# Linear attention with layer norm, conditional scale-shift, SiLU output projection and residual

A Trainium2 kernel in raw Bass, and a series of changes to it. Each change is traced through the code, then its result is given.

For each of two batches the kernel first walks four 512-token chunks: `x_in` is normalised into `z`, transposed, and multiplied into keys and queries, while the masked key exponentials, taken against a running maximum, accumulate `g_acc`. It then turns `g_acc` into the block matrix `att`, and for each chunk forms `y`, normalises it, applies the scale and shift derived from `cond`, a SiLU, the output projection and the residual held in `res`. The sync queue loads and stores, the tensor queue transposes and multiplies into eight PSUM banks, the scalar queue evaluates activations and PSUM copies, the vector queue does statistics and sums, and the GPSIMD queue computes low-order remainders. Most buffers and banks are single or two-slot and are reused throughout. Only semaphores with running counts order one queue against another.

## The inputs

The reference program's inputs, by name, type and shape:

~~~text
x: float32 [2, 2048, 512]
cond_2048: float32 [2, 1024]
mask_BxSx1_fk1: float32 [2, 2048, 1]
L0_cond_ln_w: float32 [512]
L0_cond_ln_b: float32 [512]
L0_cond_Wq: float32 [512, 512]
L0_cond_bq: float32 [512]
L0_cond_Wk: float32 [512, 512]
L0_cond_bk: float32 [512]
L0_cond_Wv: float32 [512, 512]
L0_cond_bv: float32 [512]
L0_cond_W_emb: float32 [1024, 1024]
L0_cond_b_emb: float32 [1024]
L0_cond_ln2_w: float32 [512]
L0_cond_ln2_b: float32 [512]
L0_cond_W_out: float32 [512, 512]
L0_cond_b_out: float32 [512]
~~~

## The kernel

This version passes the check below. Parts that the changes do not touch are left out, as marked.

~~~python
from contextlib import ExitStack
import concourse.bass as bass
from concourse import mybir
F32 = mybir.dt.float32
F32R = mybir.dt.float32r
U32 = mybir.dt.uint32
I32 = mybir.dt.int32
ALU = mybir.AluOpType
ACT = mybir.ActivationFunctionType
AX_X = mybir.AxisListType.X
P = 128
EPS = 1e-5
MASK_PENALTY = 1e6
RSQRT_SEED = 0x5F3759DF
LEAST = 3.0e38
STAT_STEPS = 20
def cond_linear_attention(nc, x, cond, mask, ln_w, ln_b, wq, bq, wk, bk, wv, bv, w_emb, b_emb,
                          ln2_w, ln2_b, w_out, b_out, out):
    B, S, D = x.shape
    TE = cond.shape[1]
    DH = 64
    NB = D // P
    C = 4 * P
    NT = C // P
    NC = S // C
    NTE = TE // P
    H = D // DH
    YW = P + 2
    YS = 2 * P
    assert NT == 4 and NB == 4 and H == 8 and B == 2 and NC == 4 and NTE == 8
    x_tok = x.rearrange("b (n p) d -> p (b n) d", p=P)
    out_tok = out.rearrange("b (n p) d -> p (b n) d", p=P)
    mask_row = mask.rearrange("b s o -> o (b s)")
    LNW, LNB, BK, LN2W, LN2B, BEMB = 0, NB, 2 * NB, 3 * NB, 4 * NB, 5 * NB
    COND = BEMB + 2 * NB
    ROWS = COND + B * NTE
    FIRST = BK
    with ExitStack() as ctx:
        def sb(name, shape, dt=F32):
            return ctx.enter_context(nc.sbuf_tensor(name, shape, dt))
        def sem(name):
            return ctx.enter_context(nc.semaphore(name))
        ps = ctx.enter_context(nc.psum_tensor("ps", [P, 8, 512], F32))
        A, BB = 0, 4
# ... lines 45 to 49 left out
        ident = sb("ident", [P, P])
        ln_rows = sb("ln_rows", [FIRST, P])
        vec_rows = sb("vec_rows", [ROWS - FIRST, P])
        cols = sb("cols", [P, ROWS])
        semb = sb("semb", [P, NTE, B])
        semb_t = sb("semb_t", [P, B * NTE])
# ... lines 56 to 75 left out
        def stat_tiles(n):
            return {"raw": sb(n + "_raw", [P, NT, 6]), "mv": sb(n + "_mv", [P, NT, 2]),
                    "v": sb(n + "_v", [P, NT]), "bits": sb(n + "_bits", [P, NT], U32),
                    "y": sb(n + "_y", [P, NT], I32), "a": sb(n + "_a", [P, NT]),
                    "b": sb(n + "_b", [P, NT]), "r": sb(n + "_r", [P, NT]),
                    "shift": sb(n + "_shift", [P, NT])}
# ... lines 82 to 86 left out
        def eqT(g):
            return g_acc[:] if g == NC + 1 else z[:]
# ... lines 89 to 94 left out
        NW = len(wemb)
        emb_rows = g_acc[0:B, 0:2, :].rearrange("b k d -> b (k d)")
        wk_raw, wq_raw, wv_raw, wo_raw = g_acc[:], ekTm[:], wv_sc[:], res[:]
        bk_rows = qs[:, 0, :]
        ones = eq[:, 0, 0:P]
        lnb_wide = qs[:, 1, :].rearrange("p (c d) -> p c d", c=NB)
        names = """ln_in vec_in wk_in wq_in wv_in wo_in bias_in ident0 ident_ok ones_ok vec_ps cols_ok
            lnb_ok bias_ps bk_row_ok bk_ps bk_ok bq_ok wk_hi_ok wq_hi_ok wv_ok wo_hi_ok wk_lo_ok wq_lo_ok wo_lo_ok
            sig_ok semb_step semb_ok emb_ps emb_ok embT_ps embc_ok ab_step att0
            x_ok mask_ok pen_ok penb_ok xstat x_norm z_ok zT_ps zT_hi_ok zT_lo_ok z_hi_ok z_lo_ok
            k_ps k_max k_nmax k_exp k_masked k_shift k_saved k_alpha zs_step
            ek_ps ek_hi_ok ek_lo_ok g_ps g_ok q_ps q_sum q_max q_shift q_exp reset_ok
            rz_ok gT_ps gT_ok att_ps att_step
            eqT_ps eqT_ok y_ps y_rec y_ok ystat y_norm yn_ok ynT_ps u_ok th_ok h_ok h_hi_ok h_lo_ok
            o_ps o_ok res_b""".split()
        s = {n: sem(n) for n in names}
# ... lines 111 to 113 left out
        def blk(t, n):
            return t[:, n * P:(n + 1) * P]
        block = ctx.enter_context(nc.Block())
        @block.sync
        def _(sp):
            def load_x(i):
                sp.dma_start(x_in[:], x_tok[:, bass.ts(i, NT), :]).then_inc(s["x_ok"], 16)
            def load_mask(i):
                sp.dma_start(mrow[:], mask_row[0:1, bass.ts(i, C)].broadcast_to([P, C])).then_inc(s["mask_ok"], 16)
            def load_res(g, t):
                sp.dma_start(res[:, t, :], x_tok[:, NT * g + t, :]).then_inc(res_in[t], 16)
            def load_wemb(first, end):
                for n in range(first, end):
                    h, t = n // NTE, n % NTE
                    sp.dma_start(wemb[n % NW], w_emb[t * P:(t + 1) * P, h * D:(h + 1) * D]).then_inc(wemb_in[n], 16)
            def next_x(i):
                sp.wait_ge(s["z_ok"], NT * i + NT)
                load_x(i + 1)
            def next_mask(i):
                sp.wait_ge(s["k_masked"], NB * i + NB)
                load_mask(i + 1)
            for v, at in ((ln_w, LNW), (ln_b, LNB)):
                sp.dma_start(ln_rows[at:at + NB, :], v.rearrange("(c p) -> c p", p=P)).then_inc(s["ln_in"], 16)
            for v, at in ((bk, BK), (ln2_w, LN2W), (ln2_b, LN2B), (b_emb, BEMB)):
                n = v.shape[0] // P
                sp.dma_start(vec_rows[at - FIRST:at - FIRST + n, :], v.rearrange("(c p) -> c p", p=P)).then_inc(s["vec_in"], 16)
            sp.dma_start(vec_rows[COND - FIRST:, :], cond.rearrange("b (t p) -> (b t) p", p=P)).then_inc(s["vec_in"], 16)
            load_mask(0)
            for v, to in ((bq, bq_all), (bv, bv_all), (b_out, bo_all)):
                sp.dma_start(to[:], v.rearrange("(o d) -> o d", o=1).broadcast_to([P, D])).then_inc(s["bias_in"], 16)
            sp.dma_start(wo_raw, w_out.rearrange("(c p) n -> p c n", p=P)).then_inc(s["wo_in"], 16)
            for b in range(B):
                i0 = b * NC
                if b == 0:
                    next_x(0)
                next_mask(i0)
                with sp.Fori(1, NC - 1) as c:
                    next_x(i0 + c)
                    next_mask(i0 + c)
                if b == 0:
                    sp.wait_ge(s["k_masked"], NB * NC)
                    sp.wait_ge(s["z_ok"], NT * NC)
                    load_mask(NC)
                    load_wemb(0, NW)
                    sp.wait_ge(s["emb_ps"], 1)
                    load_wemb(NW, 2 * NTE)
                sp.wait_ge(s["att_ps"], b + 1)
                for t in range(NT):
                    load_res(i0, t)
                for g in range(i0, i0 + NC):
                    for t in range(NT):
                        sp.wait_ge(s["o_ok"], NT * g + t + 1)
                        sp.dma_start(out_tok[:, NT * g + t, :], res[:, t, :]).then_inc(stored[t], 16)
                        if g + 1 < i0 + NC:
                            if t:
                                sp.wait_ge(stored[t - 1], 16 * g + 16)
                                load_res(g + 1, t - 1)
                    if g + 1 < i0 + NC:
                        sp.wait_ge(stored[NT - 1], 16 * g + 16)
                        load_res(g + 1, NT - 1)
                    if g == i0 and b + 1 < B:
                        sp.wait_ge(s["ynT_ps"], NB * (g + 2))
                        load_x(i0 + NC)
                    if g == i0 + 2 and b + 1 < B:
                        next_x(i0 + NC)
            for t in range(NT):
                sp.wait_ge(stored[t], 16 * B * NC)
        @block.scalar
        def _(act):
            def copy(o, i, done, scale=1.0):
                act.activation(o, i, ACT.Copy, scale=scale).then_inc(s[done], 1)
            def ln_weight(f):
                return cols[:, LNW + f:LNW + f + 1]
            act.dma_start(x_in[:], x_tok[:, 0:NT, :]).then_inc(s["x_ok"], 16)
            for w, raw, done in ((wk, wk_raw, "wk_in"), (wq, wq_raw, "wq_in"), (wv, wv_raw, "wv_in")):
                act.dma_start(raw, w.rearrange("(c p) n -> p c n", p=P)).then_inc(s[done], 16)
            def normalise_x(i, z_read=False):
                act.wait_ge(s["x_norm"], i + 1)
                if z_read:
                    act.wait_ge(s["z_hi_ok"], NT * i)
                for t in range(NT):
                    if z_read:
                        act.wait_ge(s["z_lo_ok"], NT * (i - 1) + t + 1)
                    act.activation(z[:, t, :], x_in[:, t, :], ACT.Identity, bias=xst["shift"][:, t:t + 1],
                                   scale=xst["r"][:, t:t + 1]).then_inc(s["z_ok"], 1)
            def zT_high(i, bank):
                for f in range(NB):
                    act.wait_ge(s["zT_ps"], NB * i + f + 1)
                    copy(zT_hi[:, f, :], ps[:, bank + f, :], "zT_hi_ok")
            def z_high(i):
                for t in range(NT):
                    act.wait_ge(s["z_ok"], NT * i + t + 1)
                    copy(z_hi[:, t, :], z[:, t, :], "z_hi_ok")
            def k_phase(i):
                def pen_with_bias(j):
                    if j < 2:
                        act.wait_ge(s["pen_ok"], i + 1)
                    else:
                        act.wait_ge(s["k_max"], NB * i + j - 1)
                    act.activation(pen_bias[:, j % 2, :], pen[:], ACT.Identity,
                                   bias=cols[:, BK + j:BK + j + 1]).then_inc(s["penb_ok"], 1)
                def exp_k(j):
                    act.wait_ge(s["k_nmax"], NB * i + j + 1)
                    if j >= 2:
                        act.wait_ge(s["k_masked"], NB * i + j - 1)
                    act.activation(ekT[:, j % 2, :], kT[:, j % 2, :], ACT.Exp, bias=nmax[:, j:j + 1],
                                   accum_out=zs_new[:, 0, j:j + 1]).then_inc(s["k_exp"], 1)
# ... lines 221 to 227 left out
                exp_k(3)
            def exp_q(i, c, t):
                act.wait_ge(s["q_shift"], NT * i + t + 1)
                to = eq[:, c * NT + t, :] if isinstance(c, int) else \
                    eq[:, bass.ds(c * NT + t, 1), :].rearrange("p o d -> p (o d)")
                act.activation(to, qs[:, t % 2, :], ACT.Exp).then_inc(s["q_exp"], 1)
            def ek_high(i):
                for t in range(NT):
                    act.wait_ge(s["ek_ps"], NT * i + t + 1)
                    copy(ek_hi[:, t, :], ps[:, A + t, :], "ek_hi_ok")
            def phase1(i, c, first, last):
# ... lines 239 to 247 left out
                act.activation(alpha[:], dmax[:], ACT.Exp).then_inc(s["k_alpha"], 1)
                exp_q(i, c, 0)
                if last:
                    ek_high(i)
                    exp_q(i, c, 1)
                else:
                    if not first:
                        normalise_x(i + 1, z_read=True)
                    exp_q(i, c, 1)
                    exp_q(i, c, 2)
                    zT_high(i + 1, BB)
                    exp_q(i, c, 3)
                    ek_high(i)
            def turn_q(g):
                for j in range(NB):
                    act.wait_ge(s["eqT_ps"], NB * g + j + 1)
                    copy(eqT(g)[:, j, :], ps[:, BB + j, :], "eqT_ok")
            def normalise_y(g):
                act.wait_ge(s["y_norm"], g + 1)
                for t in range(NT):
                    y_t = y[g % NC][:, t, :]
                    act.activation(y_t, y_t, ACT.Identity, bias=yst[g % 2]["shift"][:, t:t + 1],
                                   scale=yst[g % 2]["r"][:, t:t + 1]).then_inc(s["yn_ok"], 1)
            def scale_shift(b, g):
                act.wait_ge(s["ab_step"], 3 * B)
                for f in range(NB):
                    act.wait_ge(s["ynT_ps"], NB * g + f + 1)
                    act.activation(u[f], ps[:, BB + f, :], ACT.Identity, bias=ab[:, b, 1, f:f + 1],
                                   scale=ab[:, b, 0, f:f + 1]).then_inc(s["u_ok"], 1)
                for f in range(NB):
                    act.wait_ge(s["u_ok"], NB * g + f + 1)
                    if g:
                        act.wait_ge(s["h_lo_ok"], NB * (g - 1) + f + 1)
                    act.activation(th[f], u[f], ACT.Tanh, scale=0.5).then_inc(s["th_ok"], 1)
            def h_high(g):
                for f in range(NB):
                    act.wait_ge(s["h_ok"], NB * g + f + 1)
                    copy(hT[g % 2][0][:, f, :], th[f], "h_hi_ok")
            act.wait_ge(s["cols_ok"], 1)
            act.wait_ge(s["wk_in"], 16)
            for f in range(NB):
# ... lines 289 to 295 left out
            for b in range(B):
                i0 = b * NC
                phase1(i0, 0, True, False)
                if b == 0:
                    act.activation(semb_t[:], cols[:, COND:ROWS], ACT.Tanh, scale=0.5).then_inc(s["sig_ok"], 1)
                    act.wait_ge(s["wo_in"], 16)
                    for f in range(NB):
                        copy(wo_hi[:, f, :], wo_raw[:, f, :], "wo_hi_ok", 0.5)
                    act.wait_ge(s["bias_ps"], 3)
                    for f in range(NB):
                        copy(wv_sc[:, f, :], wv_raw[:, f, :], "wv_ok", ln_weight(f))
                with act.Fori(1, NC - 1) as c:
                    phase1(i0 + c, c, False, False)
                phase1(i0 + NC - 1, NC - 1, False, True)
                act.wait_ge(s["z_hi_ok"], NT * (i0 + NC))
                act.wait_ge(s["z_lo_ok"], NT * (i0 + NC))
                turn_q(i0)
                act.wait_ge(s["wo_lo_ok"], NB)
                if b:
                    for t in range(NT):
                        act.wait_ge(stored[t], 16 * i0)
                for f in range(NB):
                    act.wait_ge(s["gT_ps"], NB * b + f + 1)
                    copy(gT[:, f, :], ps[:, BB + f, :], "gT_ok")
                exp_q(i0 + NC - 1, NC - 1, 2)
                exp_q(i0 + NC - 1, NC - 1, 3)
                if b == 0:
                    act.wait_ge(s["y_ps"], NT * (i0 + 1))
                turn_q(i0 + 1)
                normalise_y(i0)
                act.wait_ge(s["y_ps"], NT * (i0 + 2))
                turn_q(i0 + 2)
                scale_shift(b, i0)
                normalise_y(i0 + 1)
                act.wait_ge(s["y_ps"], NT * (i0 + 3))
                turn_q(i0 + 3)
                h_high(i0)
                for g in range(i0 + 1, i0 + NC):
                    scale_shift(b, g)
                    if g + 1 < i0 + NC:
                        normalise_y(g + 1)
                    elif b + 1 < B:
                        act.wait_ge(s["y_ps"], NT * (i0 + NC))
                        normalise_x(i0 + NC)
                    h_high(g)
                if b + 1 < B:
                    zT_high(i0 + NC, A)
                    act.wait_ge(s["o_ps"], NT * (i0 + NC))
        @block.gpsimd
        def _(pool):
            pool.memset(ident[:], 0.0).then_inc(s["ident0"], 1)
            pool.wait_ge(s["ident0"], 1)
            pool.affine_select(out=ident[:], in_=ident[:], compare_op=ALU.not_equal, fill=1.0, base=0,
                               pattern=[[-1, P]], channel_multiplier=1).then_inc(s["ident_ok"], 1)
            pool.wait_ge(s["bias_in"], 48)
            for b in range(B):
                with pool.Fori(b * NC, b * NC + NC) as i:
                    for t in range(NT):
                        pool.wait_ge(s["z_hi_ok"], NT * i + t + 1)
                        pool.tensor_tensor(z_lo[:, t, :], z[:, t, :], z_hi[:, t, :].bitcast(F32),
                                           ALU.subtract).then_inc(s["z_lo_ok"], 1)
                with pool.Fori(b * (NC // 2), b * (NC // 2) + NC // 2) as pair:
                    for k in range(2):
                        g = 2 * pair + k
                        for f in range(NB):
                            pool.wait_ge(s["h_hi_ok"], NB * g + f + 1)
                            pool.tensor_tensor(hT[k][1][:, f, :], th[f], hT[k][0][:, f, :].bitcast(F32),
                                               ALU.subtract).then_inc(s["h_lo_ok"], 1)
                        for t in range(NT):
                            pool.wait_ge(res_in[t], 16 * g + 16)
                            pool.tensor_tensor(res[:, t, :], res[:, t, :], bo_all[:], ALU.add).then_inc(s["res_b"], 1)
        @block.vector
        def _(dve):
            def carry():
                dve.memset(go[:], 0.0)
            def tile_stats(src, st, t, step):
                dve.bn_stats(st["raw"][:, t, :], src[:, t, :]).then_inc(s[step], 1)
            def finish_stats(st, step, base, done, between=lambda k: None):
                n = NT
                def link(ins):
                    nonlocal n
                    n += 1
                    ins.then_inc(s[step], 1)
                def here():
                    between(n - 2 * NT)
                    dve.wait_ge(s[step], base + n)
# ... lines 382 to 385 left out
                here()
                link(dve.tensor_scalar(st["v"][:], st["mv"][:, :, 1], EPS, None, ALU.add))
                here()
                link(dve.tensor_scalar(st["bits"][:], st["v"][:].bitcast(U32), 1, None, ALU.logical_shift_right))
                here()
                link(dve.tensor_scalar(st["y"][:], st["bits"][:], -1.0, float(RSQRT_SEED), ALU.mult, ALU.add))
# ... lines 392 to 404 left out
            def x_stats(i):
                dve.wait_ge(s["x_ok"], 16 * i + 16)
                for t in range(NT):
                    tile_stats(x_in, xst, t, "xstat")
                finish_stats(xst, "xstat", STAT_STEPS * i, "x_norm")
            def penalty(i):
                dve.wait_ge(s["mask_ok"], 16 * i + 16)
                if not isinstance(i, int) or i:
                    dve.wait_ge(s["penb_ok"], NB * i)
                dve.tensor_scalar(pen[:], mrow[:], 1.0, MASK_PENALTY, ALU.subtract, ALU.mult).then_inc(s["pen_ok"], 1)
            def zT_low(i, bank):
                for f in range(NB):
                    dve.wait_ge(s["zT_hi_ok"], NB * i + f + 1)
                    dve.tensor_tensor(zT_lo[:, f, :], ps[:, bank + f, :], zT_hi[:, f, :].bitcast(F32),
                                      ALU.subtract).then_inc(s["zT_lo_ok"], 1)
            def k_phase(i):
                def masked(j):
                    dve.wait_ge(s["k_exp"], NB * i + j + 1)
                    dve.scalar_tensor_tensor(out=ekTm[:, j, :], in0=ekT[:, j % 2, :], scalar=1.0, in1=mrow[:],
                                             op0=ALU.mult, op1=ALU.mult,
                                             accum_out=zs_new[:, 1, j:j + 1]).then_inc(s["k_masked"], 1)
                for j in range(NB):
# ... lines 427 to 437 left out
                    dve.wait_ge(s["k_max"], n)
                    dve.tensor_scalar(nmax[:, j:j + 1], kmax_new[:, j:j + 1], -1.0, None, ALU.mult).then_inc(s["k_nmax"], 1)
                masked(NB - 1)
            def g_phase(i):
                for j in range(NB):
                    dve.wait_ge(s["k_alpha"], i + 1)
                    dve.wait_ge(s["g_ps"], NB * i + j + 1)
                    dve.scalar_tensor_tensor(out=g_acc[:, j, :], in0=g_acc[:, j, :], scalar=alpha[:, j:j + 1],
                                             in1=ps[:, A + j, :], op0=ALU.mult, op1=ALU.add).then_inc(s["g_ok"], 1)
            def q_tile(i, t, bank):
                n = NT * i + t + 1
                dve.wait_ge(s["q_ps"], n)
                if t >= 2:
                    dve.wait_ge(s["q_exp"], NT * i + t - 1)
                dve.tensor_tensor(qs[:, t % 2, :], ps[:, bank, :], bq_all[:], ALU.add).then_inc(s["q_sum"], 1)
                q_heads = qs[:, t % 2, :].rearrange("p (h d) -> p h d", h=H)
                dve.wait_ge(s["q_sum"], n)
                dve.tensor_reduce(qmax[:, t % 2, :], q_heads, AX_X, ALU.max).then_inc(s["q_max"], 1)
                dve.wait_ge(s["q_max"], n)
                dve.tensor_tensor(q_heads, q_heads, qmax[:, t % 2, :].unsqueeze(2).broadcast_to([P, H, DH]),
                                  ALU.subtract).then_inc(s["q_shift"], 1)
            def ek_low(i):
                for t in range(NT):
                    dve.wait_ge(s["ek_hi_ok"], NT * i + t + 1)
                    dve.tensor_tensor(ek_lo[:, t, :], ps[:, A + t, :], ek_hi[:, t, :].bitcast(F32),
                                      ALU.subtract).then_inc(s["ek_lo_ok"], 1)
            def phase1(i, first, left):
# ... lines 465 to 483 left out
                if left:
                    penalty(i + 1)
                if left > 1 and not first:
                    x_stats(i + 2)
            def reset(b):
                if b:
                    dve.wait_ge(s["k_saved"], NC * b)
                    dve.wait_ge(s["att_step"], 6 * b)
                    dve.wait_ge(s["embT_ps"], 1)
                dve.memset(kmax[:], -LEAST)
                dve.memset(zs[:], 0.0)
                dve.memset(g_acc[:], 0.0).then_inc(s["reset_ok"], 1)
                dve.wait_ge(s["reset_ok"], b + 1)
            def condition_scale():
                dve.wait_ge(s["embT_ps"], 1)
                for b in range(B):
                    dve.tensor_tensor(emb_cols[:, b, :], ps[:, BB + 3, 0:2 * B * NB].rearrange("p (c b) -> p b c", b=B)[:, b, :],
                                      cols[:, BEMB:BEMB + 2 * NB], ALU.add).then_inc(s["embc_ok"], 1)
                dve.wait_ge(s["embc_ok"], B)
                for b in range(B):
                    for k, w in ((0, LN2W), (1, LN2B)):
                        dve.scalar_tensor_tensor(out=ab[:, b, k, :], in0=emb_cols[:, b, 0:NB], scalar=1.0,
                                                 in1=cols[:, w:w + NB], op0=ALU.add, op1=ALU.mult).then_inc(s["ab_step"], 1)
                    dve.wait_ge(s["ab_step"], 3 * b + 2)
                    dve.tensor_tensor(ab[:, b, 1, :], ab[:, b, 1, :], emb_cols[:, b, NB:2 * NB],
                                      ALU.add).then_inc(s["ab_step"], 1)
# ... lines 510 to 514 left out
                def of_head(t, h):
                    return t[rows[h], :].rearrange("p (q h d) -> p q h d", q=NB, h=2)[:, :, h, :]
# ... lines 517 to 528 left out
            def y_tile(g, t):
                n = NT * g + t + 1
                tile = ps[:, A + 2 * (t % 2):A + 2 * (t % 2) + 2, :].rearrange("p k (q c) -> p (k q) c", c=YS)
                rec_t = rec[:, t % 2, :].rearrange("p (q h) -> p q h", h=2)
                dve.wait_ge(s["y_ps"], n)
                if n > 2:
                    dve.wait_ge(s["y_ok"], n - 2)
                dve.reciprocal(rec_t, tile[:, :, P:YW]).then_inc(s["y_rec"], 1)
                dve.wait_ge(s["y_rec"], n)
                dve.tensor_tensor(y[g % NC][:, t, :].rearrange("p (q h d) -> p q h d", q=NB, h=2),
                                  tile[:, :, 0:P].rearrange("p q (h d) -> p q h d", h=2),
                                  rec_t.unsqueeze(3).broadcast_to([P, NB, 2, DH]), ALU.mult).then_inc(s["y_ok"], 1)
            def y_tile_stats(g, t):
                dve.wait_ge(s["y_ok"], NT * g + t + 1)
                tile_stats(y[g % NC], yst[g % 2], t, "ystat")
            def y_finish(g, between=lambda k: None):
                finish_stats(yst[g % 2], "ystat", STAT_STEPS * g, "y_norm", between)
            def y_with_stats(g):
                for t in range(NT + 1):
                    if t < NT:
                        y_tile(g, t)
                    if t:
                        y_tile_stats(g, t - 1)
            def every(steps, do):
                return lambda k: do(k // steps) if k % steps == 0 and k // steps < 4 else None
            def silu_block(g, f):
                dve.wait_ge(s["th_ok"], NB * g + f + 1)
                dve.scalar_tensor_tensor(out=th[f], in0=th[f], scalar=1.0, in1=u[f],
                                         op0=ALU.add, op1=ALU.mult).then_inc(s["h_ok"], 1)
            def out_tile(g, t):
                dve.wait_ge(s["o_ps"], NT * g + t + 1)
                dve.wait_ge(s["res_b"], NT * g + t + 1)
                dve.tensor_tensor(res[:, t, :], ps[:, BB + t, :], res[:, t, :], ALU.add).then_inc(s["o_ok"], 1)
            dve.memset(ones, 1.0).then_inc(s["ones_ok"], 1)
            dve.memset(att[:], 0.0).then_inc(s["att0"], 1)
            dve.wait_ge(s["att0"], 1)
            dve.memset(att[0:DH, :, P:P + 1], 1.0).then_inc(s["att0"], 1)
            dve.memset(att[DH:P, :, P + 1:P + 2], 1.0).then_inc(s["att0"], 1)
            dve.wait_ge(s["vec_ps"], 1)
            dve.tensor_copy(cols[:, 0:FIRST], ps[:, 0, 0:FIRST]).then_inc(s["cols_ok"], 1)
            dve.wait_ge(s["cols_ok"], 1)
            dve.wait_ge(s["ones_ok"], 1)
            for f in range(NB):
                dve.tensor_scalar(lnb_wide[:, f, :], ones, cols[:, LNB + f:LNB + f + 1], None,
                                  ALU.mult).then_inc(s["lnb_ok"], 1)
            x_stats(0)
            def low_weights(raw, hi, lo, got, ok):
                for f in range(NB):
                    dve.wait_ge(s[got], f + 1)
                    dve.scalar_tensor_tensor(out=lo[:, f, :], in0=raw[:, f, :], scalar=cols[:, LNW + f:LNW + f + 1],
                                             in1=hi[:, f, :].bitcast(F32), op0=ALU.mult, op1=ALU.subtract).then_inc(s[ok], 1)
            dve.wait_ge(s["bias_ps"], 1)
            dve.tensor_copy(bk_rows, ps[:, 1, :]).then_inc(s["bk_row_ok"], 1)
            low_weights(wk_raw, wk_hi, wk_lo, "wk_hi_ok", "wk_lo_ok")
            dve.wait_ge(s["vec_ps"], 2)
            dve.tensor_copy(cols[:, FIRST:ROWS], ps[:, 0, 0:ROWS - FIRST]).then_inc(s["cols_ok"], 1)
            dve.wait_ge(s["cols_ok"], 2)
            dve.wait_ge(s["bk_ps"], 1)
            dve.tensor_tensor(cols[:, BK:BK + NB], cols[:, BK:BK + NB],
                              ps[:, 3, :].rearrange("p (j c) -> p j c", j=NB)[:, :, 0], ALU.add).then_inc(s["bk_ok"], 1)
            penalty(0)
            zT_low(0, BB)
            low_weights(wq_raw, wq_hi, wq_lo, "wq_hi_ok", "wq_lo_ok")
            dve.wait_ge(s["bias_in"], 48)
            dve.wait_ge(s["bias_ps"], 3)
            dve.tensor_tensor(bq_all[:], bq_all[:], ps[:, 2, :], ALU.add).then_inc(s["bq_ok"], 1)
            dve.tensor_tensor(bv_all[:], bv_all[:], ps[:, 0, :], ALU.add).then_inc(s["bq_ok"], 1)
            dve.wait_ge(s["bq_ok"], 2)
            reset(0)
            x_stats(1)
            for b in range(B):
# ... lines 600 to 602 left out
                if b == 0:
# ... lines 604 to 608 left out
                    dve.wait_ge(s["sig_ok"], 1)
                    dve.scalar_tensor_tensor(out=semb_t[:], in0=semb_t[:], scalar=1.0, in1=cols[:, COND:ROWS],
                                             op0=ALU.add, op1=ALU.mult).then_inc(s["semb_step"], 1)
                    dve.wait_ge(s["semb_step"], 1)
                    dve.tensor_scalar(semb[:], semb_t[:].rearrange("p (b t) -> p t b", b=B), 0.5, None,
                                      ALU.mult).then_inc(s["semb_ok"], 1)
                with dve.Fori(1, NC - 2) as c:
                    phase1(i0 + c, False, 2)
                phase1(i0 + NC - 2, False, 1)
                phase1(i0 + NC - 1, False, 0)
                g_phase(i0 + NC - 1)
                q_tile(i0 + NC - 1, 2, BB + 3)
                if b == 0:
                    dve.wait_ge(s["emb_ps"], 1)
                    dve.tensor_copy(emb_rows[:, 0:D], ps[0:B, A, :]).then_inc(s["emb_ok"], 1)
                q_tile(i0 + NC - 1, 3, A + 3)
                att_blocks(b)
                y_with_stats(i0)
                y_finish(i0)
                if b == 0:
                    dve.wait_ge(s["emb_ps"], 2)
                    dve.tensor_copy(emb_rows[:, D:2 * D], ps[0:B, A, :]).then_inc(s["emb_ok"], 1)
                y_with_stats(i0 + 1)
                if b == 0:
                    condition_scale()
                y_finish(i0 + 1)
                for t in range(NT):
                    y_tile(i0 + 2, t)
                for t in range(NT):
                    silu_block(i0, t)
                for t in range(NT):
                    y_tile_stats(i0 + 2, t)
                y_finish(i0 + 2, every(3, lambda t: silu_block(i0 + 1, t)))
                for t in range(NT):
                    out_tile(i0, t)
                y_with_stats(i0 + 3)
                y_finish(i0 + 3, every(3, lambda t: silu_block(i0 + 2, t)))
                for t in range(NT):
                    out_tile(i0 + 1, t)
                if b + 1 < B:
                    x_stats(i0 + NC)
                for t in range(NT):
                    silu_block(i0 + 3, t)
                for t in range(NT):
                    out_tile(i0 + 2, t)
                if b + 1 < B:
                    penalty(i0 + NC)
                    zT_low(i0 + NC, A)
                    reset(b + 1)
                    x_stats(i0 + NC + 1)
                for t in range(NT):
                    out_tile(i0 + 3, t)
        @block.tensor
        def _(pe):
            def split_product(o, a, bb, start, stop):
                pe.matmul(o, a[0], bb[0], start=start, stop=False)
                pe.matmul(o, a[0], bb[1], start=False, stop=False)
                return pe.matmul(o, a[1], bb[0], start=False, stop=stop)
            def turn(o, i):
                return pe.transpose(o, i, ident[0:i.shape[0], 0:i.shape[0]])
            def turn_z(i, bank, free):
                pe.wait_ge(s["z_ok"], NT * i + NT)
                for f in range(NB):
                    free(f)
                    for t in range(NT):
                        last = turn(blk(ps[:, bank + f, :], t), blk(z[:, t, :], f))
                    last.then_inc(s["zT_ps"], 1)
            def products_k(i, free):
                for j in range(NB):
                    free(j)
                    for f in range(NB):
                        if j == 0:
                            pe.wait_ge(s["zT_lo_ok"], NB * i + f + 1)
                        last = split_product(ps[:, BB + j, :], (blk(wk_hi[:, f, :], j), blk(wk_lo[:, f, :], j)),
                                             (zT_hi[:, f, :], zT_lo[:, f, :]), f == 0, f == NB - 1)
                    last.then_inc(s["k_ps"], 1)
            def products_q(i, t, bank):
                for f in range(NB):
                    last = split_product(ps[:, bank, :], (blk(zT_hi[:, f, :], t), blk(zT_lo[:, f, :], t)),
                                         (wq_hi[:, f, :], wq_lo[:, f, :]), f == 0, f == NB - 1)
                last.then_inc(s["q_ps"], 1)
            def products_all_q(i):
                for t in range(NT):
                    pe.wait_ge(s["k_max"], NB * i + t + 1)
                    products_q(i, t, BB + t)
            def turn_k(i):
                pe.wait_ge(s["k_masked"], NB * i + NB)
                for t in range(NT):
                    for j in range(NB):
                        last = turn(blk(ps[:, A + t, :], j), blk(ekTm[:, j, :], t))
                    last.then_inc(s["ek_ps"], 1)
            def products_g(i):
                for t in range(NT):
                    pe.wait_ge(s["z_lo_ok"], NT * i + t + 1)
                    for j in range(NB):
                        if t == 0:
                            pe.wait_ge(s["ek_lo_ok"], NT * i + j + 1)
                        last = split_product(ps[:, A + j, :], (blk(ek_hi[:, t, :], j), blk(ek_lo[:, t, :], j)),
                                             (z_hi[:, t, :], z_lo[:, t, :]), t == 0, t == NT - 1)
                        if t == NT - 1:
                            last.then_inc(s["g_ps"], 1)
            def turn_q(g, free):
                pe.wait_ge(s["q_exp"], NT * g + NT)
                for j in range(NB):
                    free(j)
                    for t in range(NT):
                        last = turn(blk(ps[:, BB + j, :], t), blk(eq[:, (g % NC) * NT + t, :], j))
                    last.then_inc(s["eqT_ps"], 1)
            def products_y(g):
                pe.wait_ge(s["eqT_ok"], NB * g + NB)
                for t in range(NT):
                    if NT * g + t > 1:
                        pe.wait_ge(s["y_ok"], NT * g + t - 1)
                    for q in range(NB):
                        bank, at = A + 2 * (t % 2) + q // 2, (q % 2) * YS
                        last = pe.matmul(ps[:, bank, at:at + YW], blk(eqT(g)[:, q, :], t), att[:, q, :], start=True, stop=True)
                    last.then_inc(s["y_ps"], 1)
            def turn_y(g, free):
                pe.wait_ge(s["yn_ok"], NT * g + NT)
                for f in range(NB):
                    free(f)
                    for t in range(NT):
                        last = turn(blk(ps[:, BB + f, :], t), blk(y[g % NC][:, t, :], f))
                    last.then_inc(s["ynT_ps"], 1)
            def products_out(g, free):
                for t in range(NT):
                    free(t)
                    for f in range(NB):
                        if t == 0:
                            pe.wait_ge(s["h_lo_ok"], NB * g + f + 1)
                        hi, lo = hT[g % 2]
                        last = split_product(ps[:, BB + t, :], (blk(hi[:, f, :], t), blk(lo[:, f, :], t)),
                                             (wo_hi[:, f, :], wo_lo[:, f, :]), f == 0, f == NB - 1)
                    last.then_inc(s["o_ps"], 1)
            def condition(h, bank):
                for t in range(NTE):
                    n = NTE * h + t
                    pe.wait_ge(wemb_in[n], 16)
                    last = pe.matmul(ps[0:B, bank, :], semb[:, t, :], wemb[n % NW], start=(t == 0), stop=(t == NTE - 1))
                last.then_inc(s["emb_ps"], 1)
            def ready(name, n):
                return lambda k: pe.wait_ge(s[name], n + k)
            pe.wait_ge(s["ident_ok"], 1)
            pe.wait_ge(s["ln_in"], 2 * 16)
            turn(ps[:, 0, 0:FIRST], ln_rows[:]).then_inc(s["vec_ps"], 1)
            pe.wait_ge(s["lnb_ok"], NB)
            for bank, raw, got in ((1, wk_raw, "wk_in"), (2, wq_raw, "wq_in")):
                pe.wait_ge(s[got], 16)
                for f in range(NB):
                    last = pe.matmul(ps[:, bank, :], lnb_wide[:, f, :], raw[:, f, :], start=(f == 0), stop=(f == NB - 1))
                last.then_inc(s["bias_ps"], 1)
            pe.wait_ge(s["bk_row_ok"], 1)
            for j in range(NB):
                last = turn(blk(ps[:, 3, :], j), blk(bk_rows, j))
            last.then_inc(s["bk_ps"], 1)
            turn_z(0, BB, lambda f: None)
            pe.wait_ge(s["vec_in"], 5 * 16)
            pe.wait_ge(s["cols_ok"], 1)
            turn(ps[:, 0, 0:ROWS - FIRST], vec_rows[:]).then_inc(s["vec_ps"], 1)
            pe.wait_ge(s["cols_ok"], 2)
            pe.wait_ge(s["wv_in"], 16)
            for f in range(NB):
                last = pe.matmul(ps[:, 0, :], lnb_wide[:, f, :], wv_raw[:, f, :], start=(f == 0), stop=(f == NB - 1))
            last.then_inc(s["bias_ps"], 1)
            pe.wait_ge(s["wk_lo_ok"], NB)
            for b in range(B):
                i0 = b * NC
                products_k(i0, ready("o_ok", NT * (i0 - 1) + 1) if b else lambda j: None)
                if b == 0:
                    pe.wait_ge(s["wq_lo_ok"], NB)
# ... lines 779 to 782 left out
                turn_k(i0)
                with pe.Fori(1, NC - 1) as c:
                    i = i0 + c
                    products_k(i, lambda j: None)
                    products_g(i - 1)
                    products_all_q(i)
# ... lines 789 to 791 left out
                i = i0 + NC - 1
                products_k(i, lambda j: None)
                products_g(i - 1)
                for t in range(2):
# ... lines 796 to 799 left out
                pe.wait_ge(s["k_max"], NB * i + NB)
                turn_q(i0, lambda j: pe.wait_ge(s["q_sum"], NT * i + j + 1) if j < 2 else None)
                products_g(i)
                pe.wait_ge(s["eqT_ok"], NB * i0 + NB)
# ... lines 804 to 821 left out
                last.then_inc(s["att_ps"], 1)
                turn_q(i0 + 1, lambda j: None)
                if b == 0:
                    pe.wait_ge(s["emb_ok"], 1)
                pe.wait_ge(s["q_sum"], NT * i + NT)
                pe.wait_ge(s["att_step"], 6 * b + 6)
                products_y(i0)
                if b == 0:
                    pe.wait_ge(s["y_ok"], NT - 1)
                    condition(1, A)
                    pe.wait_ge(s["emb_ok"], 2)
                products_y(i0 + 1)
                if b == 0:
                    for k in range(2 * NB):
                        last = turn(ps[:, BB + 3, B * k:B * k + B], blk(emb_rows, k))
                    last.then_inc(s["embT_ps"], 1)
                    turn_q(i0 + 2, lambda j: pe.wait_ge(s["embc_ok"], B) if j == 3 else None)
                else:
                    turn_q(i0 + 2, lambda j: None)
                turn_y(i0, ready("eqT_ok", NB * (i0 + 2) + 1))
                products_y(i0 + 2)
                turn_q(i0 + 3, ready("u_ok", NB * i0 + 1))
                turn_y(i0 + 1, ready("eqT_ok", NB * (i0 + 3) + 1))
                products_out(i0, ready("u_ok", NB * (i0 + 1) + 1))
                turn_y(i0 + 2, ready("o_ok", NT * i0 + 1))
                products_y(i0 + 3)
                products_out(i0 + 1, ready("u_ok", NB * (i0 + 2) + 1))
                turn_y(i0 + 3, ready("o_ok", NT * (i0 + 1) + 1))
                products_out(i0 + 2, ready("u_ok", NB * (i0 + 3) + 1))
                if b + 1 < B:
                    turn_z(i0 + NC, A, lambda f: None)
                products_out(i0 + NC - 1, ready("o_ok", NT * (i0 + NC - 2) + 1))
_INS = ["x", "cond_2048", "mask_BxSx1_fk1"] + ["L0_cond_" + n for n in (
    "ln_w", "ln_b", "Wq", "bq", "Wk", "bk", "Wv", "bv", "W_emb", "b_emb", "ln2_w", "ln2_b", "W_out", "b_out")]
def kernel(**inputs):
    import numpy as _np
    import concourse.bacc as _bacc
    from concourse import mybir as _mybir
    from concourse.bass_utils import run_bass_kernel_spmd as _run
    nc = _bacc.Bacc("TRN2", target_bir_lowering=False, num_devices=1)
    arrays, args = {}, []
    for name in _INS:
        a = _np.ascontiguousarray(inputs[name])
        arrays[f"in_{name}_dram"] = a
        args.append(nc.dram_tensor(f"in_{name}_dram", a.shape, _mybir.dt.from_np(a.dtype), kind="ExternalInput").ap())
    shape = _np.shape(inputs["x"])
    args.append(nc.dram_tensor("out_dram", shape, _mybir.dt.float32, kind="ExternalOutput").ap())
# ... lines 869 to 872 left out
~~~

## The check

Each version is built for the chip and then run in the instruction-level simulator with its race detector on. The run must end, and the outputs must be finite and agree with the reference within bounds. A version can fail by a data race (a PSUM bank conflict among them), a semaphore race, a deadlock, NaN or inf, wrong values, a read of memory that it has not written, or a refusal by the build. The simulator fills memory that was never written with NaN and refuses most reads of bytes that still belong to an earlier tile.

## Change 1, to the kernel above

~~~diff
--- before.py
+++ after.py
@@ -126,10 +126,9 @@
                 for n in range(first, end):
                     h, t = n // NTE, n % NTE
                     sp.dma_start(wemb[n % NW], w_emb[t * P:(t + 1) * P, h * D:(h + 1) * D]).then_inc(wemb_in[n], 16)
-            def next_x(i):
+            def next_chunk(i):
                 sp.wait_ge(s["z_ok"], NT * i + NT)
                 load_x(i + 1)
-            def next_mask(i):
                 sp.wait_ge(s["k_masked"], NB * i + NB)
                 load_mask(i + 1)
             for v, at in ((ln_w, LNW), (ln_b, LNB)):
@@ -144,12 +143,8 @@
             sp.dma_start(wo_raw, w_out.rearrange("(c p) n -> p c n", p=P)).then_inc(s["wo_in"], 16)
             for b in range(B):
                 i0 = b * NC
-                if b == 0:
-                    next_x(0)
-                next_mask(i0)
-                with sp.Fori(1, NC - 1) as c:
-                    next_x(i0 + c)
-                    next_mask(i0 + c)
+                with sp.Fori(0, NC - 1) as c:
+                    next_chunk(i0 + c)
                 if b == 0:
                     sp.wait_ge(s["k_masked"], NB * NC)
                     sp.wait_ge(s["z_ok"], NT * NC)
@@ -174,8 +169,6 @@
                     if g == i0 and b + 1 < B:
                         sp.wait_ge(s["ynT_ps"], NB * (g + 2))
                         load_x(i0 + NC)
-                    if g == i0 + 2 and b + 1 < B:
-                        next_x(i0 + NC)
             for t in range(NT):
                 sp.wait_ge(stored[t], 16 * B * NC)
         @block.scalar
~~~

The change merges `next_x` and `next_mask` into one `next_chunk`, runs it over chunks 0 to NC - 2 of each batch, and drops the `next_x(i0 + NC)` from the store loop. Two things are to be checked: whether `mrow` and `x_in` are reloaded only after their last readers, and whether the load that `x_stats(i0 + NC + 1)` awaits can be issued without an `o_ok` that follows those statistics.

`next_chunk(i)` waits for `z_ok` at `NT * i + NT` before `load_x(i + 1)`. Those four increments belong to the activations that read `x_in`, and the activations wait for `x_norm`, so the statistics are done too. The mask load waits for `k_masked` at `NB * i + NB`, raised by the operations that read `mrow`. `penalty(i)` stands ahead of them on the Vector queue, which the Trainium skill's page "PSUM — Partial Sum Buffer" calls strict FIFO. Both reloads follow their last readers.

`x_stats(i0 + NC + 1)` is `x_stats(5)` and waits for `x_ok` at 96. The scalar queue's load gives 16, `load_x(1)` to `load_x(3)` give 48 and `load_x(4)` at `g == i0` gives 16, so the count is 80. `load_x(5)` now sits in batch 1's first `next_chunk`, behind batch 0's whole store loop.

At g = 3, t = 0 that loop waits for `o_ok` at 13. The thirteenth increment is `out_tile(3, 0)`, queued on Vector behind `x_stats(5)`. Sync holds at 12 of 13 and Vector at 80 of 96, each waiting for the other.

Verdict: it deadlocks.

Result: the version deadlocked.

~~~text
DeadlockException: Deadlock detected!
simulate(): machine quiescent with 24 timeline(s) still parked — deadlock:
  core 0 I-1262: parked on SemWait { wait: SyncWait { sync_type: semaphore, id: 144, ant_name: Some("z_hi_ok"), wait_mode: sem_ge_reg, wait_value: None, wait_reg: Some("Pool_tmp_1259") }, receive_overhead_ns: 35 }
  core 0 I-1264: parked on DeviceAcquire { device: Engine { engine: Pool, component: WAIT_STAGE }, role: OTHER, parts: DeviceParts { mask: 65535, mode: 0 } }
  core 0 I-167: parked on SemWait { wait: SyncWait { sync_type: semaphore, id: 186, ant_name: Some("o_ok"), wait_mode: sem_ge_imm, wait_value: Some(13), wait_reg: None }, receive_overhead_ns: 0 }
[cut]
~~~

## Change 2, to the kernel above

~~~diff
--- before.py
+++ after.py
@@ -628,9 +628,8 @@
                 if b == 0:
                     dve.wait_ge(s["emb_ps"], 2)
                     dve.tensor_copy(emb_rows[:, D:2 * D], ps[0:B, A, :]).then_inc(s["emb_ok"], 1)
+                    condition_scale()
                 y_with_stats(i0 + 1)
-                if b == 0:
-                    condition_scale()
                 y_finish(i0 + 1)
                 for t in range(NT):
                     y_tile(i0 + 2, t)
@@ -655,9 +654,12 @@
                     penalty(i0 + NC)
                     zT_low(i0 + NC, A)
                     reset(b + 1)
+                out_tile(i0 + 3, 0)
+                out_tile(i0 + 3, 1)
+                if b + 1 < B:
                     x_stats(i0 + NC + 1)
-                for t in range(NT):
-                    out_tile(i0 + 3, t)
+                out_tile(i0 + 3, 2)
+                out_tile(i0 + 3, 3)
         @block.tensor
         def _(pe):
             def split_product(o, a, bb, start, stop):
@@ -667,10 +669,11 @@
             def turn(o, i):
                 return pe.transpose(o, i, ident[0:i.shape[0], 0:i.shape[0]])
             def turn_z(i, bank, free):
-                pe.wait_ge(s["z_ok"], NT * i + NT)
                 for f in range(NB):
                     free(f)
                     for t in range(NT):
+                        if f == 0:
+                            pe.wait_ge(s["z_ok"], NT * i + t + 1)
                         last = turn(blk(ps[:, bank + f, :], t), blk(z[:, t, :], f))
                     last.then_inc(s["zT_ps"], 1)
             def products_k(i, free):
~~~

The change calls `condition_scale` before `y_with_stats(i0 + 1)`, places `x_stats(i0 + NC + 1)` between the last `out_tile` calls, and makes `turn_z` wait on `z_ok` tile by tile. Two things are to be checked: whether `embT_ps` can be raised without any `y_ok` from `y_with_stats(i0 + 1)`, and whether every transpose in `turn_z` reads a tile of `z` that is already normalised.

On the PE queue `embT_ps` is raised after `products_y(i0 + 1)`. In batch 0 that call has g = 1, and `pe.wait_ge(s["y_ok"], NT * g + t - 1)` asks for 3, 4, 5 and 6. Each `y_tile` raises `y_ok` once, so `y_with_stats(i0)` supplies 4 and the fifth comes from the first tile of `y_with_stats(i0 + 1)`. Vector now runs `condition_scale()` ahead of that call, and it begins with `dve.wait_ge(s["embT_ps"], 1)`.

In `turn_z`, the activations of `normalise_x` write `z[:, t, :]` in order of t and raise `z_ok` once each. The wait at `NT * i + t + 1` therefore covers tile t in pass f = 0, and passes 1 to 3 start with all four tiles counted. This place holds.

The circle is in batch 0. PE passes `emb_ok` at 2, issues tiles 0 and 1, and stops at `y_ok` 5 with the count at 4. The `emb_rows` transposes lie behind that wait, so `embT_ps` stays at 0. Vector stays inside `condition_scale`, so the tile that would raise `y_ok` to 5 never runs.

Verdict: it deadlocks.

Result: the version deadlocked.

~~~text
DeadlockException: Deadlock detected!
simulate(): machine quiescent with 49 timeline(s) still parked — deadlock:
  core 0 I-1201: parked on SemWait { wait: SyncWait { sync_type: semaphore, id: 183, ant_name: Some("h_hi_ok"), wait_mode: sem_ge_reg, wait_value: None, wait_reg: Some("Pool_tmp_1198") }, receive_overhead_ns: 35 }
  core 0 I-1203: parked on DeviceAcquire { device: Engine { engine: Pool, component: WAIT_STAGE }, role: OTHER, parts: DeviceParts { mask: 65535, mode: 0 } }
  core 0 I-121: parked on SemWait { wait: SyncWait { sync_type: semaphore, id: 186, ant_name: Some("o_ok"), wait_mode: sem_ge_imm, wait_value: Some(1), wait_reg: None }, receive_overhead_ns: 0 }
[cut]
~~~

## Change 3, to the kernel above

~~~diff
--- before.py
+++ after.py
@@ -714,9 +714,9 @@
                     for t in range(NT):
                         last = turn(blk(ps[:, BB + j, :], t), blk(eq[:, (g % NC) * NT + t, :], j))
                     last.then_inc(s["eqT_ps"], 1)
-            def products_y(g):
+            def products_y(g, tiles=range(NT)):
                 pe.wait_ge(s["eqT_ok"], NB * g + NB)
-                for t in range(NT):
+                for t in tiles:
                     if NT * g + t > 1:
                         pe.wait_ge(s["y_ok"], NT * g + t - 1)
                     for q in range(NB):
@@ -724,10 +724,11 @@
                         last = pe.matmul(ps[:, bank, at:at + YW], blk(eqT(g)[:, q, :], t), att[:, q, :], start=True, stop=True)
                     last.then_inc(s["y_ps"], 1)
             def turn_y(g, free):
-                pe.wait_ge(s["yn_ok"], NT * g + NT)
                 for f in range(NB):
                     free(f)
                     for t in range(NT):
+                        if f == 0:
+                            pe.wait_ge(s["yn_ok"], NT * g + t + 1)
                         last = turn(blk(ps[:, BB + f, :], t), blk(y[g % NC][:, t, :], f))
                     last.then_inc(s["ynT_ps"], 1)
             def products_out(g, free):
~~~

The change gives `products_y` a `tiles` argument that defaults to all tiles, and replaces the single `yn_ok` wait in `turn_y` with one wait per tile in the first pass, after `free(f)`. Two things are to be checked: whether every transpose reads a tile of `y` that `normalise_y` has finished, and whether the waits in `free` can be met in their new position ahead of `yn_ok`.

`normalise_y(g)` issues four activations in order of t, each rewriting `y[g % NC][:, t, :]` in place and raising `yn_ok` once, on a strict FIFO queue. In pass f = 0 the transpose of tile t stands behind `yn_ok` at `NT * g + t + 1`; an activation still running then works on another tile's slice. Passes 1 to 3 begin with the count at `NT * g + 4`. Every printed `products_y` call passes only g, so `tiles` is the same four indices.

No PE instruction lies between `free(0)` and the first `yn_ok` wait, so their exchange withholds no work from another queue. `turn_y(i0)` and `turn_y(i0 + 1)` wait for `eqT_ok` of chunks i0 + 2 and i0 + 3, whose PE `turn_q` calls are already issued; on the scalar queue `normalise_y` of the chunk itself precedes those copies. `turn_y(i0 + 2)` and `turn_y(i0 + 3)` wait for `o_ok` from `out_tile` of i0 and i0 + 1, fed by `products_out` calls issued earlier. Each `free(f)` still precedes the first write to bank `BB + f`.

Verdict: it passes the check.

Result: the version passed the check.
